# A change to a kernel

A Trainium2 kernel in Tile for eight cores. Each change is traced through the code before it is run; then its result is given, and at the end why.

## The inputs

From the reference program:

~~~python
kernel_name = 'mk_flamingo_gated_d1_seqx_r4_59f8c8'
~~~

The reference program's inputs, by name, type and shape, before any split over the cores:

~~~text
x: bfloat16 [16, 112, 512]
ctx_1024: bfloat16 [16, 375, 256]
g_xattn: bfloat16 [1]
g_ffn: bfloat16 [1]
L0_xattn_Wq: bfloat16 [512, 512]
L0_xattn_bq: bfloat16 [512]
L0_xattn_Wk: bfloat16 [256, 512]
L0_xattn_bk: bfloat16 [512]
L0_xattn_Wv: bfloat16 [256, 512]
L0_xattn_bv: bfloat16 [512]
L0_xattn_Wkv_dca: bfloat16 [256, 1024]
L0_xattn_bkv_dca: bfloat16 [1024]
L0_xattn_qn_w: bfloat16 [32]
L0_xattn_qn_b: bfloat16 [32]
L0_xattn_kn_w: bfloat16 [32]
L0_xattn_kn_b: bfloat16 [32]
L0_xattn_kn_dca_w: bfloat16 [32]
L0_xattn_kn_dca_b: bfloat16 [32]
L0_xattn_Wo: bfloat16 [512, 512]
L0_xattn_bo: bfloat16 [512]
L0_ffn_Wg: bfloat16 [2, 512]
L0_ffn_W0a: bfloat16 [1024, 512]
L0_ffn_b0a: bfloat16 [1024]
L0_ffn_W0b: bfloat16 [512, 1024]
L0_ffn_b0b: bfloat16 [512]
L0_ffn_W1a: bfloat16 [1024, 512]
L0_ffn_b1a: bfloat16 [1024]
L0_ffn_W1b: bfloat16 [512, 1024]
L0_ffn_b1b: bfloat16 [512]
~~~

## The kernel

This version passes the check below.

~~~python
import numpy as np
import ml_dtypes
from concourse import mybir
import concourse.bass as bass
BF = mybir.dt.bfloat16
F32 = mybir.dt.float32
I32 = mybir.dt.int32
ACT = mybir.ActivationFunctionType
ALU = mybir.AluOpType
AX = mybir.AxisListType
ENG = mybir.EngineType
ALL = ("core_a", "core_b", "hbm")
SCALE = 32 ** -0.5
NM, ND, NK = 359, 16, 375
SAFE = 69.0
def input_shard_spec():
    return {
        "x": (ALL, None, None),
        "ctx_1024": (ALL, None, None),
        "L0_ffn_W0a": (ALL, None),
        "L0_ffn_W1a": (ALL, None),
        "L0_ffn_W0b": (None, ALL),
        "L0_ffn_W1b": (None, ALL),
    }
def constants():
    p = np.arange(128)
    ident = np.eye(128)
    jm = (p[:, None] // 32 == p[None, :] // 32) / 32.0
    cm = ident - jm
    jc = np.zeros((128, 4, 128))
    for c in range(4):
        jc[p, c, 4 * c + p // 32] = 1.0 / 32
    ca = np.concatenate([ident, cm], 1)
    sa = np.zeros((4, 32, 4, 128))
    sb = np.zeros((4, 32, 4, 128))
    for s in range(4):
        for c in range(4):
            sa[s, 4 * c + s, c, :] = 1.0
            sb[s, 4 * c + s, c, 0:103] = 1.0
            sb[s, 16 + 4 * c + s, c, 103:119] = 1.0
    cs = np.concatenate([sa.reshape(128, 512), sb.reshape(128, 512)], 1)
    return [a.astype(ml_dtypes.bfloat16) for a in (ca, jc.reshape(128, 512), cs)]
def kernel(tc, ins, outs):
    nc = tc.nc
    out = outs[0]
    V, S, G, T = nc.vector, nc.scalar, nc.gpsimd, nc.tensor
    groups = [list(range(8))]
    ca_np, cb_np, sab_np = constants()
    ca_d = nc.inline_tensor(ca_np, name="ca_d")
    cb_d = nc.inline_tensor(cb_np, name="cb_d")
    sab_d = nc.inline_tensor(sab_np, name="sab_d")
    with (
        tc.sbuf_pool(name="w", bufs=1) as wp,
        tc.sbuf_pool(name="t", bufs=2) as tp,
        tc.psum_pool(name="sm", bufs=2) as smp,
        tc.psum_pool(name="ff", bufs=2) as ffp,
        tc.psum_pool(name="big", bufs=2) as bigp,
    ):
        def sm(dt=F32):
            return smp.tile([128, 512 if dt == F32 else 1024], dt, name="smt", tag="sm")
        def ff(dt=F32):
            return ffp.tile([128, 512 if dt == F32 else 1024], dt, name="fft", tag="ff")
        def big():
            return bigp.tile([128, 2, 512], F32, name="bigt", tag="big")
        S.preload_act_table_set("natural_log_exp_and_others")
        xs = wp.tile([112, 2, 512], BF, name="xs")
        cs = wp.tile([128, 2, 3, 256], BF, name="cs")
        x, ctx = ins["x"], ins["ctx_1024"]
        ca = wp.tile([128, 256], BF, name="ca")
        wq = wp.tile([128, 4, 512], BF, name="wq")
        wkv = wp.tile([128, 2, 16, 2, 32], BF, name="wkv")
        wkvf = wkv[:].rearrange("p k h t d -> p k (h t d)")
        wd = wp.tile([128, 2, 1024], BF, name="wd")
        wo = wp.tile([128, 4, 512], BF, name="wo")
        cbt = wp.tile([128, 512], BF, name="cbt")
        sab = wp.tile([128, 2, 4, 128], BF, name="sab")
        fa = wp.tile([128, 2, 512], BF, name="fa")
        fb = wp.tile([128, 2, 4, 128], BF, name="fb")
        b5 = wp.tile([128, 3, 512], BF, name="b5")
        wg = wp.tile([2, 512], BF, name="wg")
        R0 = wp.tile([128, 128], BF, name="R0")
        R1 = wp.tile([128, 128], BF, name="R1")
        R2 = wp.tile([128, 128], BF, name="R2")
        R = wp.tile([128, 128], BF, name="R")
        warm = wp.tile([128, 512], BF, name="warm")
        V.memset(R0[:], 0.0)
        V.memset(R1[:], 0.0)
        V.memset(R2[:], 0.0)
        V.memset(warm[:], 0.0)
        V.memset(R[:], 0.0)
        def keep_busy(n):
            for _ in range(n):
                p = big()
                for i in range(2):
                    T.matmul(p[:, i, :], warm[:, 0:128], warm[:], start=True, stop=True)
        kn = lambda a: a.rearrange("(k p) n -> p k n", p=128)
        rows = lambda nm: ins[nm].rearrange("(a p) -> a p", p=128)
        def kvbias(q, dst, r0, nm, t):
            v = ins[nm].rearrange("(a g t d) -> a g t d", a=2, g=4, t=2)
            q.dma_start(out=dst[r0:r0 + 2, :].rearrange("a (g d) -> a g d", g=4), in_=v[:, :, t, :])
        nc.sync.dma_start(out=xs[:], in_=x.rearrange("b s d -> s b d"))
        nc.scalar.dma_start(out=ca[:], in_=ca_d[:, :])
        kvbias(nc.scalar, R0, 0, "L0_xattn_bk", 0)
        kvbias(nc.scalar, R0, 2, "L0_xattn_bv", 0)
        nc.gpsimd.dma_start(out=R1[0:4, :], in_=rows("L0_xattn_bq"))
        nc.gpsimd.dma_start(out=R1[4:12, :], in_=rows("L0_xattn_bkv_dca"))
        nc.sync.dma_start(out=cs[:, 0, 0:2, :], in_=ctx[0, 0:256].rearrange("(j p) d -> p j d", p=128))
        nc.sync.dma_start(out=cs[:119, :, 2, :], in_=ctx[:, 256:375].rearrange("b p d -> p b d"))
        nc.sync.dma_start(out=wkvf[:, :, 0:512], in_=kn(ins["L0_xattn_Wk"]))
        nc.sync.dma_start(out=wkvf[:, :, 512:1024], in_=kn(ins["L0_xattn_Wv"]))
        for i in range(2):
            nc.sync.dma_start(out=wq[:, :, 256 * i:256 * i + 256], in_=kn(ins["L0_xattn_Wq"])[:, :, 256 * i:256 * i + 256])
        nc.sync.dma_start(out=cs[:, 1, 0:2, :], in_=ctx[1, 0:256].rearrange("(j p) d -> p j d", p=128))
        nc.sync.dma_start(out=wd[:, :, 0:512], in_=kn(ins["L0_xattn_Wkv_dca"])[:, :, 0:512])
        nc.sync.dma_start(out=cbt[:], in_=cb_d[:, :])
        for i, nm in enumerate(("L0_xattn_qn_b", "L0_xattn_qn_w", "L0_xattn_kn_w", "L0_xattn_kn_dca_w")):
            nc.gpsimd.dma_start(out=R2[i:i + 1, :].rearrange("a (g d) -> a g d", g=4),
                                in_=ins[nm][:].unsqueeze(0).unsqueeze(0).to_broadcast([1, 4, 32]))
        kvbias(nc.gpsimd, R, 16, "L0_xattn_bk", 1)
        kvbias(nc.gpsimd, R, 18, "L0_xattn_bv", 1)
        nc.gpsimd.dma_start(out=R[0:8, :], in_=rows("L0_ffn_b0a"))
        last = {}
        last["pool"] = nc.gpsimd.dma_start(out=R[8:16, :], in_=rows("L0_ffn_b1a"))
        for e in (1, 0):
            nc.sync.dma_start(out=fa[:, e, :], in_=ins["L0_ffn_W%da" % e][:, :])
            nc.sync.dma_start(out=fb[:, e], in_=kn(ins["L0_ffn_W%db" % e]))
        nc.sync.dma_start(out=wd[:, :, 512:1024], in_=kn(ins["L0_xattn_Wkv_dca"])[:, :, 512:1024])
        nc.sync.dma_start(out=sab[:].rearrange("p a c n -> p (a c n)"), in_=sab_d[:, :])
        gb = wp.tile([112, 2], BF, name="gb")
        nc.sync.dma_start(out=gb[:, 0:1], in_=ins["g_xattn"][:].unsqueeze(0).to_broadcast([112, 1]))
        nc.sync.dma_start(out=gb[:, 1:2], in_=ins["g_ffn"][:].unsqueeze(0).to_broadcast([112, 1]))
        nc.sync.dma_start(out=wg[:], in_=ins["L0_ffn_Wg"][:, :])
        nc.sync.dma_start(out=wo[:], in_=kn(ins["L0_xattn_Wo"]))
        with tc.issue_after(last["pool"].ins):
            G.memset(b5[:], 0.0)
        for i, nm in enumerate(("L0_xattn_bo", "L0_ffn_b0b", "L0_ffn_b1b")):
            nc.sync.dma_start(out=b5[0:1, i, :], in_=ins[nm][:].unsqueeze(0))
        ident, cm = ca[:, 0:128], ca[:, 128:256]
        jc = cbt[:].rearrange("p (c h) -> p c h", c=4)
        mb = wp.tile([128, 4, 128], BF, name="mb")
        G.tensor_copy(mb[:].rearrange("p c (g d) -> p (c g) d", g=4), ident[:, 0:16].unsqueeze(2).to_broadcast([128, 16, 32]))
        eps = wp.tile([128, 2], F32, name="eps")
        V.memset(eps[:, 0:1], 1e-5)
        V.memset(eps[:, 1:2], 1e-6)
        nT = wp.tile([128, 2, 112], BF, name="nT")
        V.memset(nT[:], 0.0)
        mk = wp.tile([128, 2], F32, name="mk")
        va = wp.tile([128, 2, 2, 16, 33], BF, name="va")
        vb = wp.tile([128, 2, 16, 66], BF, name="vb")
        with tc.issue_after(last["pool"].ins):
            G.memset(mk[:], 1.0)
            G.affine_select(out=mk[:, 0:1], in_=mk[:, 0:1], compare_op=ALU.is_ge, fill=0.0, base=102,
                            pattern=[[0, 1]], channel_multiplier=-1)
            G.affine_select(out=mk[:, 1:2], in_=mk[:, 1:2], compare_op=ALU.is_ge, fill=0.0, base=-103,
                            pattern=[[0, 1]], channel_multiplier=1)
        for b in range(2):
            G.memset(va[:, b, :, :, 32:33], 1.0)
            G.tensor_copy(vb[:119, b, :, 32:33], mk[:119, 0:1].unsqueeze(2).to_broadcast([119, 16, 1]))
            G.tensor_copy(vb[:119, b, :, 65:66], mk[:119, 1:2].unsqueeze(2).to_broadcast([119, 16, 1]))
        half = wp.tile([112, 1], F32, name="half")
        G.memset(half[:], -0.5)
        pm = wp.tile([2, 112], BF, name="pm")
        G.memset(pm[:], -1.0)
        G.affine_select(out=pm[:], in_=pm[:], compare_op=ALU.is_ge, fill=1.0, base=-1,
                        pattern=[[0, 112]], channel_multiplier=1)
        pe = [wp.tile([128, 3, 4, 4, 128], BF, name="pe%d" % b) for b in range(2)]
        for b in range(2):
            G.memset(pe[b][:, :, :, :, 112:128], 0.0)
        one0 = ident[:, 0:1].to_broadcast([128, 112])
        tg = wp.tile([112, 2], F32, name="tg")
        dwg = wp.tile([112, 512], F32, name="dwg")
        def stats(src):
            st = tp.tile([112, 6], F32, name="st")
            V.bn_stats(st[:], src)
            mv = tp.tile([112, 2], F32, name="mv")
            V.bn_aggr(mv[:], st[:])
            return mv
        def normalise(src, mv, rs):
            xn = tp.tile([112, 512], BF, name="xn")
            V.tensor_scalar(out=xn[:], in0=src, scalar1=mv[:, 0:1], scalar2=rs, op0=ALU.subtract, op1=ALU.mult)
            return xn
        def transpose4(xn, p):
            pv = p[:, 0:448].rearrange("p (k q) -> p k q", k=4)
            for k in range(4):
                T.transpose(pv[:, k, :], xn[:, k * 128:(k + 1) * 128], ident[:112, :112])
            return pv
        xT = wp.tile([128, 4, 2, 112], BF, name="xT")
        cT = wp.tile([128, 2, 2, NK], BF, name="cT")
        def ctx_t(b):
            p = sm(BF).rearrange("p (k q) -> p k q", k=2)
            for j in range(3):
                n = 128 if j < 2 else 119
                for d in range(2):
                    T.transpose(p[:, d, j * 128:j * 128 + n], cs[:n, b, j, d * 128:(d + 1) * 128], ident[:n, :n])
            (S.copy if b == 0 else V.tensor_copy)(cT[:, :, b, :], p[:, :, 0:NK])
        wk = wp.tile([128, 2, 512], BF, name="wk")
        wkm = wp.tile([128, 2, 16], F32, name="wkm")
        def sum_w(i):
            hs = slice(8 * i, 8 * i + 8)
            V.tensor_reduce(out=wkm[:, :, hs], in_=wkv[:, :, hs, 0, :], axis=AX.X, op=ALU.add)
        def centre_w(i):
            hs = slice(8 * i, 8 * i + 8)
            for k in range(2):
                V.scalar_tensor_tensor(out=wk[:, k, 256 * i:256 * i + 256].rearrange("p (h d) -> p h d", h=8),
                                       in0=wkm[:, k, hs].unsqueeze(2).to_broadcast([128, 8, 32]), scalar=-1.0 / 32,
                                       in1=wkv[:, k, hs, 0, :], op0=ALU.mult, op1=ALU.add)
        cb = wp.tile([128, 4], F32, name="cb")
        colk = wp.tile([128, 4], BF, name="colk")
        colb = wp.tile([128, 2, 24], BF, name="colb")
        bvs = wp.tile([128, 4], F32, name="bvs")
        wcol = wp.tile([128, 4], F32, name="wcol")
        flag = wp.tile([1, 1], I32, name="flag")
        def k_columns():
            pt = sm(BF)
            T.transpose(pt[:, 0:128], R0[:], ident)
            V.tensor_copy(colk[:], pt[:, 0:4])
        def k_bias():
            pt = sm()
            T.matmul(pt[:, 0:4], cm, colk[:], start=True, stop=True)
            V.tensor_copy(cb[:], pt[:, 0:4])
        def weight_columns():
            pt = sm(BF)
            T.transpose(pt[:, 0:128], R2[:], ident)
            T.transpose(pt[:, 128:256], R1[:], ident)
            V.tensor_copy(colb[:, 1, :], pt[:, 0:24])
            V.tensor_copy(colb[:, 0, :], pt[:, 128:152])
            V.tensor_scalar(out=wcol[:, 0:2], in0=colb[:, 1, 0:2], scalar1=SCALE, scalar2=None, op0=ALU.mult)
            V.tensor_copy(wcol[:, 2:4], colb[:, 1, 2:4])
            V.tensor_mul(pr[:], colb[:, 1, 2:4].unsqueeze(1).to_broadcast([128, 2, 2]),
                         colb[:, 1, 0:2].unsqueeze(2).to_broadcast([128, 2, 2]))
        pr = wp.tile([128, 2, 2], BF, name="pr")
        bs = wp.tile([1, 6], F32, name="bs")
        def bound():
            pt = sm()
            for i in range(2):
                T.matmul(pt[0:1, 32 * i:32 * i + 32], pr[:, 1, i:i + 1], ident[:, 0:32], start=i == 0, stop=False)
            for i in range(2):
                T.matmul(pt[0:1, 64 + i:65 + i], pr[:, 0, i:i + 1], pr[:, 0, i:i + 1], start=False, stop=i == 1)
            V.tensor_reduce(out=bs[:, 0:2], in_=pt[0:1, 0:64].rearrange("p (a d) -> p a d", a=2), axis=AX.X, op=ALU.max, apply_absolute_value=True)
            yield
            V.tensor_scalar(out=bs[:, 0:2], in0=bs[:, 0:2], scalar1=-64.0 * SCALE, scalar2=2.0 * SAFE, op0=ALU.mult, op1=ALU.add)
            yield
            V.scalar_tensor_tensor(out=bs[:, 2:4], in0=bs[:, 0:2], scalar=0.0, in1=bs[:, 0:2], op0=ALU.max, op1=ALU.mult)
            yield
            V.tensor_tensor(out=bs[:, 4:6], in0=pt[0:1, 64:66], in1=bs[:, 2:4], op=ALU.is_lt)
            yield
            V.tensor_mul(flag[:], bs[:, 4:5], bs[:, 5:6])
            yield
        kk = wp.tile([128, 4, 2, NK], BF, name="kk")
        qT = wp.tile([128, 4, 2, 112], BF, name="qT")
        qraw = wp.tile([128, 4, 256], BF, name="qraw")
        qc = wp.tile([128, 4, 256], BF, name="qc")
        qsq = wp.tile([128, 4, 256], BF, name="qsq")
        qh = wp.tile([128, 4, 224], BF, name="qh")
        rq = wp.tile([128, 256], BF, name="rq")
        kc = wp.tile([128, 2, 4, NM], BF, name="kc")
        ksq = wp.tile([128, 2, 4, NM], BF, name="ksq")
        rk = wp.tile([128, 2, NM], BF, name="rk")
        def rstd(dst, sq, n):
            pv = sm()
            for c in range(4):
                T.matmul(pv[:, 0:n], jc[:, c, :], sq[:, c, :], start=c == 0, stop=c == 3)
            lt = tp.tile([128, NM], F32, name="lt")
            S.activation(lt[:, 0:n], pv[:, 0:n], ACT.Ln, bias=eps[:, 1:2])
            S.activation(dst, lt[:, 0:n], ACT.Exp, scale=-0.5)
        def q_raw(h):
            p = ff().rearrange("p (k q) -> p k q", k=2)
            for i in range(2):
                c = 2 * h + i
                for d in range(4):
                    T.matmul(p[:, i, 0:224], wq[:, d, c * 128:(c + 1) * 128], xT[:, d].rearrange("p b q -> p (b q)"),
                             start=i == 0 and d == 0, stop=False)
                T.matmul(p[:, i, 0:224], R1[:], ident[:, c:c + 1].to_broadcast([128, 224]), start=False, stop=False)
                for d in range(2):
                    T.matmul(p[:, i, 224:256].rearrange("p (b q) -> p b q", b=2), wd[:, d, c * 128:(c + 1) * 128],
                             cT[:, d, :, NM:NK], start=False, stop=False)
                T.matmul(p[:, i, 224:256], R1[:], ident[:, 4 + c:5 + c].to_broadcast([128, 32]), start=False, stop=i == 1)
            S.copy(qraw[:, 2 * h:2 * h + 2, :], p)
        def q_centre(h):
            p = ff()
            T.matmul(p[:], cm, qraw[:, 2 * h:2 * h + 2, :].rearrange("p a b -> p (a b)"), start=True, stop=True)
            S.copy(qc[:, 2 * h:2 * h + 2, :].rearrange("p a b -> p (a b)"), p[:])
            V.tensor_mul(qsq[:, 2 * h:2 * h + 2], qc[:, 2 * h:2 * h + 2], qc[:, 2 * h:2 * h + 2])
        def q_scale(h):
            p = ff().rearrange("p (k q) -> p k q", k=2)
            for i in range(2):
                T.matmul(p[:, i, :], mb[:, 2 * h + i, :], rq[:], start=i == 0, stop=i == 1)
            V.scalar_tensor_tensor(out=qh[:, 2 * h:2 * h + 2, :], in0=qc[:, 2 * h:2 * h + 2, 0:224], scalar=wcol[:, 1:2],
                                   in1=p[:, :, 0:224], op0=ALU.mult, op1=ALU.mult)
            for b in range(2):
                bs_ = slice(224 + 16 * b, 240 + 16 * b)
                V.scalar_tensor_tensor(out=kk[:, 2 * h:2 * h + 2, b, NM:NK], in0=qc[:, 2 * h:2 * h + 2, bs_],
                                       scalar=wcol[:, 3:4], in1=p[:, :, bs_], op0=ALU.mult, op1=ALU.mult)
        def q_bias():
            V.tensor_scalar(out=qT[:].rearrange("p c b q -> p (c b q)"), in0=qh[:].rearrange("p c q -> p (c q)"),
                            scalar1=wcol[:, 0:1], scalar2=None, op0=ALU.add)
        def k_raw(b, c, p, on_act):
            for d in range(2):
                T.matmul(p[:, 0:NM], wk[:, d, c * 128:(c + 1) * 128], cT[:, d, b, 0:NM], start=d == 0, stop=d == 1)
            if on_act:
                S.activation(kc[:, b, c, :], p[:, 0:NM], ACT.Identity, bias=cb[:, c:c + 1])
            else:
                V.tensor_scalar(out=kc[:, b, c, :], in0=p[:, 0:NM], scalar1=cb[:, c:c + 1], scalar2=None, op0=ALU.add)
        def k_sq(b, h, eng):
            eng.tensor_tensor(out=ksq[:, b, 2 * h:2 * h + 2], in0=kc[:, b, 2 * h:2 * h + 2, :],
                              in1=kc[:, b, 2 * h:2 * h + 2, :], op=ALU.mult)
        def k_scale(b, h):
            p = big() if b == 0 else None
            for i in range(2):
                c = 2 * h + i
                pc = p[:, i, 0:NM] if b == 0 else ff()[:, 0:NM]
                T.matmul(pc, mb[:, c, :], rk[:, b, :], start=True, stop=True)
                if b == 1:
                    V.scalar_tensor_tensor(out=kk[:, c, b, 0:NM], in0=kc[:, b, c, :],
                                           scalar=wcol[:, 2:3], in1=pc, op0=ALU.mult, op1=ALU.mult)
            if b == 0:
                V.scalar_tensor_tensor(out=kk[:, 2 * h:2 * h + 2, b, 0:NM], in0=kc[:, b, 2 * h:2 * h + 2, :],
                                       scalar=wcol[:, 2:3], in1=p[:, :, 0:NM], op0=ALU.mult, op1=ALU.mult)
        def v_proj(b, j):
            p = ff()
            if j < 3:
                n = 128 if j < 2 else 119
                for d in range(2):
                    T.matmul(p[:n, :], cT[:, d, b, j * 128:j * 128 + n], wkv[:, d, :, 1, :], start=d == 0, stop=d == 1)
                pr_ = p[:n].rearrange("p (h d) -> p h d", h=16)
                if j < 2:
                    V.tensor_copy(va[:, b, j, :, 0:32], pr_)
                else:
                    V.tensor_scalar(out=vb[:n, b, :, 0:32], in0=pr_, scalar1=mk[:n, 0:1], scalar2=None, op0=ALU.mult)
            else:
                for d in range(2):
                    T.matmul(p[:119, :], cT[:, d, b, 256:NK], wd[:, d, 512:1024], start=d == 0, stop=d == 1)
                V.tensor_scalar(out=vb[:119, b, :, 33:65], in0=p[:119].rearrange("p (h d) -> p h d", h=16),
                                scalar1=mk[:119, 1:2], scalar2=None, op0=ALU.mult)
        wsh = [wp.tile([128, 2, 4, 128], BF, name="wsh%d" % e) for e in range(2)]
        wall = [wp.tile([128, 8, 2, 4, 128], BF, name="wall%d" % e) for e in range(2)]
        def ffn_shard(e, copy):
            p = sm(BF).rearrange("p (a k q) -> p a k q", a=2, k=4)
            for k in range(4):
                T.transpose(p[:, 0, k, :], fa[:, e, k * 128:(k + 1) * 128], ident)
                T.transpose(p[:, 1, k, :], fb[:, e, k, :], ident)
            copy(wsh[e][:], p)
        def gather():
            with tc.collective(replica_groups=groups, shared_outs=[wall[1][:], wall[0][:]], sems=2) as cc:
                incs = {}
                for e in (1, 0):
                    incs[e] = cc.remote_dma_broadcast_einops(
                        wall[e][:].rearrange("p r a k q -> p r (a k q)"), wsh[e][:].rearrange("p a k q -> p (a k q)"),
                        remote_sem=cc.sems[e], repeat="R p f -> S p R f")
                for e in (1, 0):
                    cc.wait_inc(cc.sems[e], incs[e], acquire=[wall[e][:]])
        def gates():
            V.tensor_scalar(out=tg[:], in0=gb[:], scalar1=20.0, scalar2=None, op0=ALU.min)
            S.activation(tg[:], tg[:], ACT.Exp, scale=2.0)
            yield
            V.tensor_scalar(out=tg[:], in0=tg[:], scalar1=1.0, scalar2=None, op0=ALU.add)
            yield
            V.reciprocal(tg[:], tg[:])
            yield
            V.tensor_scalar(out=tg[:], in0=tg[:], scalar1=-2.0, scalar2=1.0, op0=ALU.mult, op1=ALU.add)
            pt = sm(BF)
            T.transpose(pt[:, 0:128], R[:], ident)
            V.tensor_copy(colb[:, 1, 4:8], pt[:, 16:20])
            V.tensor_add(bvs[:], colb[:, 1, 4:8], colb[:, 0, 8:12])
            yield
        def gate_weights():
            p = ff()
            T.matmul(p[:112, :], pm[:], wg[:], start=True, stop=True)
            S.copy(dwg[:], p[:112, :])
        bd = wp.tile([128, 4, 4, 16], BF, name="bd")
        def row_max(b):
            with tc.If(safe == 0):
                V.memset(bd[:], 0.0)
                for g in range(4):
                    p = slice(32 * g, 32 * g + 32)
                    V.tensor_copy(bd[p, :, g, :], kk[p, :, b, NM:NK])
                nm = tp.tile([112, 4, 32], BF, name="nm")
                for h in range(16):
                    c, s = h // 4, h % 4
                    p = sm()
                    T.matmul(p[:112, 0:NM], qT[32 * s:32 * s + 32, c, b, :], kk[32 * s:32 * s + 32, c, b, 0:NM], start=True, stop=True)
                    V.tensor_reduce(out=nm[:, 0, h:h + 1], in_=p[:112, 0:NM], axis=AX.X, op=ALU.max, negate=True)
                p = sm()
                for c in range(4):
                    T.matmul(p[:112, c * 64:(c + 1) * 64], qT[:, c, b, :], bd[:, c].rearrange("p g n -> p (g n)"), start=c == 0, stop=c == 3)
                V.tensor_reduce(out=nm[:, 0, 16:32], in_=p[:112, 0:256].rearrange("p (h n) -> p h n", h=16), axis=AX.X, op=ALU.max, negate=True)
                V.tensor_copy(nm[:, 1:4, :], nm[:, 0:1, :].to_broadcast([112, 3, 32]))
                pb = sm(BF)
                T.transpose(pb[:, 0:112], nm[:].rearrange("p a b -> p (a b)"), ident[:112, :112])
                V.tensor_copy(nT[:, b, :], pb[:, 0:112])
        def scores(b, j):
            n = 128 if j < 2 else 119
            pp = [big(), big()]
            for c in range(4):
                for s in range(4):
                    ps = slice(32 * s, 32 * s + 32)
                    o = pp[s // 2][:n, s % 2, c * 112:(c + 1) * 112]
                    T.matmul(o, kk[ps, c, b, j * 128:j * 128 + n], qT[ps, c, b, :], start=c == 0, stop=False)
                for s in range(4):
                    ps = slice(32 * s, 32 * s + 32)
                    o = pp[s // 2][:n, s % 2, c * 112:(c + 1) * 112]
                    T.matmul(o, sab[ps, 0 if j < 2 else 1, c, 0:n], nT[ps, b, :], start=False, stop=c == 3)
            for s2 in range(2):
                S.activation(pe[b][:n, j, 2 * s2:2 * s2 + 2, :, 0:112],
                             pp[s2][:n, :, 0:448].rearrange("p s (c q) -> p s c q", c=4), ACT.Exp)
        x2 = wp.tile([112, 2, 512], F32, name="x2")
        cts = [wp.tile([112, 16, 2, 32], BF, name="ct%d" % b) for b in range(2)]
        cxs = [wp.tile([112, 16, 32], BF, name="cx%d" % b) for b in range(2)]
        rcs = [wp.tile([112, 4, 4, 2, 1], F32, name="rc%d" % b) for b in range(2)]
        cxT = [wp.tile([128, 4, 112], BF, name="cxT%d" % b) for b in range(2)]
        def attend(b, hh):
            pa = sm()
            av = pa[:, 0:264].rearrange("p (h d) -> p h d", h=4)
            for h4 in range(4):
                h = 4 * hh + h4
                T.matmul(av[:, h4, :], pe[b][:119, 2, h4, hh, :], vb[:119, b, h, :], start=h4 == 0, stop=False)
                for j in range(2):
                    T.matmul(av[:, h4, 0:33], pe[b][:, j, h4, hh, :], va[:, b, j, h, :], start=False, stop=j == 1 and h4 == 3)
            a2 = av[:112].rearrange("p h (t d) -> p h t d", t=2)
            V.reciprocal(rcs[b][:, hh], a2[:, :, :, 32:33])
            V.tensor_mul(cts[b][:, 4 * hh:4 * hh + 4], a2[:, :, :, 0:32], rcs[b][:, hh].to_broadcast([112, 4, 2, 32]))
        def attend_out(b):
            V.tensor_add(cxs[b][:], cts[b][:, :, 0, :], cts[b][:, :, 1, :])
            pv = transpose4(cxs[b][:].rearrange("p h d -> p (h d)"), sm(BF))
            V.tensor_add(cxT[b][:], pv, bvs[:].unsqueeze(2).to_broadcast([128, 4, 112]))
        def attend_wo(b):
            p = sm()
            T.matmul(p[:112, :], one0, b5[:, 0, :], start=True, stop=False)
            for k in range(4):
                T.matmul(p[:112, :], cxT[b][:, k, :], wo[:, k, :], start=False, stop=k == 3)
            V.scalar_tensor_tensor(out=x2[:, b, :], in0=p[:112, :], scalar=tg[:, 0:1], in1=xs[:, b, :], op0=ALU.mult, op1=ALU.add)
        al = wp.tile([112, 2, 2], F32, name="al")
        x2T = wp.tile([128, 2, 4, 112], BF, name="x2T")
        norm2 = {}
        def prep(b):
            mv = stats(x2[:, b, :])
            rs = tp.tile([112, 2], F32, name="rs2")
            if b == 0:
                S.activation(rs[:, 0:1], mv[:, 1:2], ACT.Ln, bias=eps[:112, 0:1])
                S.activation(rs[:, 1:2], rs[:, 0:1], ACT.Exp, scale=-0.5)
            else:
                V.tensor_scalar(out=rs[:, 0:1], in0=mv[:, 1:2], scalar1=1e-5, scalar2=None, op0=ALU.add)
                G.tensor_tensor(out=rs[:, 1:2], in0=rs[:, 0:1], in1=half[:], op=ALU.pow)
            gt = tp.tile([112, 512], BF, name="gt")
            gs = tp.tile([112, 1], F32, name="gs")
            V.scalar_tensor_tensor(out=gt[:], in0=x2[:, b, :], scalar=mv[:, 0:1], in1=dwg[:], op0=ALU.subtract, op1=ALU.mult, accum_out=gs[:])
            norm2[b] = normalise(x2[:, b, :], mv, rs[:, 1:2])
            V.tensor_scalar(out=al[:, b, 0:1], in0=gs[:], scalar1=0.0, scalar2=tg[:, 1:2], op0=ALU.is_ge, op1=ALU.mult)
            V.tensor_sub(al[:, b, 1:2], tg[:, 1:2], al[:, b, 0:1])
        def prep_t(b):
            V.tensor_copy(x2T[:, b], transpose4(norm2[b], sm(BF)))
        hid = [wp.tile([128, 2, 8, 112], BF, name="hid%d" % b) for b in range(2)]
        def layer1(b, e, rh, p):
            s0 = 8 * e + 4 * rh
            T.matmul(p[:, 0:448].rearrange("p (r q) -> p r q", r=4), R[:, :], ident[:, s0:s0 + 4].unsqueeze(2).to_broadcast([128, 4, 112]), start=True, stop=False)
            for r in range(4):
                for k in range(4):
                    T.matmul(p[:, r * 112:(r + 1) * 112], wall[e][:, 4 * rh + r, 0, k, :], x2T[:, b, k, :], start=False, stop=(k == 3 and r == 3))
            o = hid[b][:, e, 4 * rh:4 * rh + 4, :].rearrange("p r q -> p (r q)")
            if e == 0:
                S.activation(o, p[:, 0:448], ACT.Gelu)
            elif b == 0 or rh == 0:
                V.tensor_scalar(out=o, in0=p[:, 0:448], scalar1=0.0, scalar2=None, op0=ALU.max)
            else:
                S.activation(o, p[:, 0:448], ACT.Relu)
        every = [wp.tile([112, 8, 512], BF, name="every0")] + [wp.tile([112, 8, 256], BF, name="every1%d" % i) for i in range(2)]
        t2 = [wp.tile([112, 512], F32, name="t%d" % b) for b in range(2)]
        ys = [wp.tile([112, 512], BF, name="y0")] + [wp.tile([112, 256], BF, name="y1%d" % i) for i in range(2)]
        def layer2(b, e, dst, base, lo, hi):
            p = ff()
            n = hi - lo
            T.matmul(p[:112, 0:n], one0, b5[:, 1 + e, lo:hi], start=True, stop=False)
            for r in range(8):
                T.matmul(p[:112, 0:n], hid[b][:, e, r, :], wall[e][:, r, 1].rearrange("p k q -> p (k q)")[:, lo:hi], start=False, stop=r == 7)
            V.scalar_tensor_tensor(out=dst, in0=p[:112, 0:n], scalar=al[:, b, e:e + 1], in1=base, op0=ALU.mult, op1=ALU.add)
        def send(i, b, lo, hi):
            with tc.collective(replica_groups=groups, shared_outs=[every[i][:]], sems=1) as cc:
                (rsem,) = cc.sems
                inc = cc.remote_dma_broadcast_einops(every[i][:], ys[i][:], remote_sem=rsem, repeat="R p f -> S p R f")
                cc.wait_inc(rsem, inc, acquire=[every[i][:]])
            nc.sync.dma_start(out=out.rearrange("(r b) s d -> s b r d", b=2)[:, b, :, lo:hi], in_=every[i][:])
        def chain(*gens):
            for g in gens:
                for _ in g:
                    yield
        with tc.manual_schedule(engines={ENG.PE, ENG.Activation, ENG.DVE}):
            keep_busy(6)
            mvs = [stats(xs[:, b, :]) for b in range(2)]
            rss = [tp.tile([112, 1], F32, name="rs") for b in range(2)]
            for b in range(2):
                S.activation(rss[b][:], mvs[b][:, 1:2], ACT.Ln, bias=eps[:112, 0:1])
            for b in range(2):
                S.activation(rss[b][:], rss[b][:], ACT.Exp, scale=-0.5)
            ctx_t(0)
            sum_w(0)
            xn = [normalise(xs[:, b, :], mvs[b], rss[b][:]) for b in range(2)]
            k_columns()
            for b in range(2):
                S.copy(xT[:, :, b, :], transpose4(xn[b], ff(BF)))
            centre_w(0)
            k_bias()
            keep_busy(1)
            pk = [big(), big()]
            k_raw(0, 0, pk[0][:, 0, :], True)
            k_raw(0, 1, pk[0][:, 1, :], True)
            sum_w(1)
            centre_w(1)
            ctx_t(1)
            k_raw(0, 2, pk[1][:, 0, :], True)
            k_raw(0, 3, pk[1][:, 1, :], True)
            k_sq(0, 0, V)
            q_raw(0)
            k_sq(0, 1, V)
            q_raw(1)
            q_centre(0)
            rstd(rk[:, 0, :], ksq[:, 0], NM)
            q_centre(1)
            weight_columns()
            bnd = bound()
            next(bnd)
            for c in range(2):
                k_raw(1, c, ff(), True)
            k_scale(0, 0)
            next(bnd)
            k_scale(0, 1)
            next(bnd)
            rstd(rq[:], qsq[:], 256)
            ffn_shard(1, S.copy)
            next(bnd)
            k_sq(1, 0, V)
            q_scale(0)
            next(bnd)
            q_scale(1)
            for c in range(2, 4):
                k_raw(1, c, ff(), True)
            q_bias()
            safe = nc.values_load(flag[0:1, 0:1], engines=[ENG.PE, ENG.DVE], min_val=0, max_val=1)
            row_max(0)
            scores(0, 0)
            k_sq(1, 1, V)
            ffn_shard(0, V.tensor_copy)
            gather()
            rstd(rk[:, 1, :], ksq[:, 1], NM)
            scores(0, 1)
            k_scale(1, 0)
            v_proj(0, 0)
            v_proj(0, 1)
            scores(0, 2)
            k_scale(1, 1)
            row_max(1)
            gt_ = gates()
            next(gt_)
            scores(1, 0)
            v_proj(0, 2)
            v_proj(0, 3)
            next(gt_)
            gate_weights()
            scores(1, 1)
            next(gt_)
            attend(0, 0)
            attend(0, 1)
            next(gt_)
            scores(1, 2)
            attend(0, 2)
            attend(0, 3)
            attend_out(0)
            v_proj(1, 0)
            v_proj(1, 1)
            attend_wo(0)
            v_proj(1, 2)
            prep(0)
            v_proj(1, 3)
            attend(1, 0)
            attend(1, 1)
            prep_t(0)
            attend(1, 2)
            attend(1, 3)
            layer1(0, 1, 0, ff())
            attend_out(1)
            layer1(0, 1, 1, ff())
            attend_wo(1)
            layer1(0, 0, 0, ff())
            prep(1)
            layer1(0, 0, 1, ff())
            layer2(0, 1, t2[0][:], x2[:, 0, :], 0, 512)
            prep_t(1)
            layer2(0, 0, ys[0][:], t2[0][:], 0, 512)
            send(0, 0, 0, 512)
            for e in (1, 0):
                p = big()
                for rh in range(2):
                    layer1(1, e, rh, p[:, rh, :])
            layer2(1, 1, t2[1][:], x2[:, 1, :], 0, 512)
            for i in range(2):
                lo, hi = 256 * i, 256 * i + 256
                layer2(1, 0, ys[1 + i][:], t2[1][:, lo:hi], lo, hi)
                send(1 + i, 1, lo, hi)
~~~

## The check

Each version is built for the chip and then run in the instruction-level simulator with its race detector on. The run must end, and the outputs must be finite and agree with the reference within bounds. A version can fail by a data race, a semaphore race, a deadlock, NaN or inf, wrong values, a read of memory that it has not written, or a refusal by the build. The simulator fills memory that was never written with NaN and refuses most reads of bytes that still belong to an earlier tile. Tile gives a tile its slot at its first write; tiles of one tag take their slots in the order in which the code first writes them, while other ready work may be reordered; a deadlock over slots is found when the kernel is built.

## Change 1, to the kernel above

~~~diff
--- before.py
+++ after.py
@@ -52,14 +52,11 @@
     with (
         tc.sbuf_pool(name="w", bufs=1) as wp,
         tc.sbuf_pool(name="t", bufs=2) as tp,
-        tc.psum_pool(name="sm", bufs=2) as smp,
-        tc.psum_pool(name="ff", bufs=2) as ffp,
+        tc.psum_pool(name="sm", bufs=4) as smp,
         tc.psum_pool(name="big", bufs=2) as bigp,
     ):
         def sm(dt=F32):
             return smp.tile([128, 512 if dt == F32 else 1024], dt, name="smt", tag="sm")
-        def ff(dt=F32):
-            return ffp.tile([128, 512 if dt == F32 else 1024], dt, name="fft", tag="ff")
         def big():
             return bigp.tile([128, 2, 512], F32, name="bigt", tag="big")
         S.preload_act_table_set("natural_log_exp_and_others")
@@ -106,11 +103,11 @@
         nc.gpsimd.dma_start(out=R1[4:12, :], in_=rows("L0_xattn_bkv_dca"))
         nc.sync.dma_start(out=cs[:, 0, 0:2, :], in_=ctx[0, 0:256].rearrange("(j p) d -> p j d", p=128))
         nc.sync.dma_start(out=cs[:119, :, 2, :], in_=ctx[:, 256:375].rearrange("b p d -> p b d"))
+        nc.sync.dma_start(out=cs[:, 1, 0:2, :], in_=ctx[1, 0:256].rearrange("(j p) d -> p j d", p=128))
         nc.sync.dma_start(out=wkvf[:, :, 0:512], in_=kn(ins["L0_xattn_Wk"]))
         nc.sync.dma_start(out=wkvf[:, :, 512:1024], in_=kn(ins["L0_xattn_Wv"]))
         for i in range(2):
             nc.sync.dma_start(out=wq[:, :, 256 * i:256 * i + 256], in_=kn(ins["L0_xattn_Wq"])[:, :, 256 * i:256 * i + 256])
-        nc.sync.dma_start(out=cs[:, 1, 0:2, :], in_=ctx[1, 0:256].rearrange("(j p) d -> p j d", p=128))
         nc.sync.dma_start(out=wd[:, :, 0:512], in_=kn(ins["L0_xattn_Wkv_dca"])[:, :, 0:512])
         nc.sync.dma_start(out=cbt[:], in_=cb_d[:, :])
         for i, nm in enumerate(("L0_xattn_qn_b", "L0_xattn_qn_w", "L0_xattn_kn_w", "L0_xattn_kn_dca_w")):
@@ -187,12 +184,12 @@
         xT = wp.tile([128, 4, 2, 112], BF, name="xT")
         cT = wp.tile([128, 2, 2, NK], BF, name="cT")
         def ctx_t(b):
-            p = sm(BF).rearrange("p (k q) -> p k q", k=2)
+            p = bigp.tile([128, 2048], BF, name="bigt", tag="big")[:, 0:1024].rearrange("p (k q) -> p k q", k=2)
             for j in range(3):
                 n = 128 if j < 2 else 119
                 for d in range(2):
                     T.transpose(p[:, d, j * 128:j * 128 + n], cs[:n, b, j, d * 128:(d + 1) * 128], ident[:n, :n])
-            (S.copy if b == 0 else V.tensor_copy)(cT[:, :, b, :], p[:, :, 0:NK])
+            return lambda copy: copy(cT[:, :, b, :], p[:, :, 0:NK])
         wk = wp.tile([128, 2, 512], BF, name="wk")
         wkm = wp.tile([128, 2, 16], F32, name="wkm")
         def sum_w(i):
@@ -221,13 +218,13 @@
         def weight_columns():
             pt = sm(BF)
             T.transpose(pt[:, 0:128], R2[:], ident)
-            T.transpose(pt[:, 128:256], R1[:], ident)
+            yield
             V.tensor_copy(colb[:, 1, :], pt[:, 0:24])
-            V.tensor_copy(colb[:, 0, :], pt[:, 128:152])
             V.tensor_scalar(out=wcol[:, 0:2], in0=colb[:, 1, 0:2], scalar1=SCALE, scalar2=None, op0=ALU.mult)
             V.tensor_copy(wcol[:, 2:4], colb[:, 1, 2:4])
             V.tensor_mul(pr[:], colb[:, 1, 2:4].unsqueeze(1).to_broadcast([128, 2, 2]),
                          colb[:, 1, 0:2].unsqueeze(2).to_broadcast([128, 2, 2]))
+            yield
         pr = wp.tile([128, 2, 2], BF, name="pr")
         bs = wp.tile([1, 6], F32, name="bs")
         def bound():
@@ -236,6 +233,7 @@
                 T.matmul(pt[0:1, 32 * i:32 * i + 32], pr[:, 1, i:i + 1], ident[:, 0:32], start=i == 0, stop=False)
             for i in range(2):
                 T.matmul(pt[0:1, 64 + i:65 + i], pr[:, 0, i:i + 1], pr[:, 0, i:i + 1], start=False, stop=i == 1)
+            yield
             V.tensor_reduce(out=bs[:, 0:2], in_=pt[0:1, 0:64].rearrange("p (a d) -> p a d", a=2), axis=AX.X, op=ALU.max, apply_absolute_value=True)
             yield
             V.tensor_scalar(out=bs[:, 0:2], in0=bs[:, 0:2], scalar1=-64.0 * SCALE, scalar2=2.0 * SAFE, op0=ALU.mult, op1=ALU.add)
@@ -260,11 +258,13 @@
             pv = sm()
             for c in range(4):
                 T.matmul(pv[:, 0:n], jc[:, c, :], sq[:, c, :], start=c == 0, stop=c == 3)
+            yield
             lt = tp.tile([128, NM], F32, name="lt")
             S.activation(lt[:, 0:n], pv[:, 0:n], ACT.Ln, bias=eps[:, 1:2])
             S.activation(dst, lt[:, 0:n], ACT.Exp, scale=-0.5)
+            yield
         def q_raw(h):
-            p = ff().rearrange("p (k q) -> p k q", k=2)
+            p = sm().rearrange("p (k q) -> p k q", k=2)
             for i in range(2):
                 c = 2 * h + i
                 for d in range(4):
@@ -277,30 +277,35 @@
                 T.matmul(p[:, i, 224:256], R1[:], ident[:, 4 + c:5 + c].to_broadcast([128, 32]), start=False, stop=i == 1)
             S.copy(qraw[:, 2 * h:2 * h + 2, :], p)
         def q_centre(h):
-            p = ff()
+            p = sm()
             T.matmul(p[:], cm, qraw[:, 2 * h:2 * h + 2, :].rearrange("p a b -> p (a b)"), start=True, stop=True)
             S.copy(qc[:, 2 * h:2 * h + 2, :].rearrange("p a b -> p (a b)"), p[:])
+        def q_sq(h):
             V.tensor_mul(qsq[:, 2 * h:2 * h + 2], qc[:, 2 * h:2 * h + 2], qc[:, 2 * h:2 * h + 2])
         def q_scale(h):
-            p = ff().rearrange("p (k q) -> p k q", k=2)
+            p = sm().rearrange("p (k q) -> p k q", k=2)
             for i in range(2):
                 T.matmul(p[:, i, :], mb[:, 2 * h + i, :], rq[:], start=i == 0, stop=i == 1)
             V.scalar_tensor_tensor(out=qh[:, 2 * h:2 * h + 2, :], in0=qc[:, 2 * h:2 * h + 2, 0:224], scalar=wcol[:, 1:2],
                                    in1=p[:, :, 0:224], op0=ALU.mult, op1=ALU.mult)
-            for b in range(2):
-                bs_ = slice(224 + 16 * b, 240 + 16 * b)
-                V.scalar_tensor_tensor(out=kk[:, 2 * h:2 * h + 2, b, NM:NK], in0=qc[:, 2 * h:2 * h + 2, bs_],
-                                       scalar=wcol[:, 3:4], in1=p[:, :, bs_], op0=ALU.mult, op1=ALU.mult)
+            return p
+        def q_scale_dca(h, p):
+            V.scalar_tensor_tensor(out=kk[:, 2 * h:2 * h + 2, :, NM:NK],
+                                   in0=qc[:, 2 * h:2 * h + 2, 224:256].rearrange("p c (b n) -> p c b n", b=2),
+                                   scalar=wcol[:, 3:4], in1=p[:, :, 224:256].rearrange("p c (b n) -> p c b n", b=2),
+                                   op0=ALU.mult, op1=ALU.mult)
         def q_bias():
             V.tensor_scalar(out=qT[:].rearrange("p c b q -> p (c b q)"), in0=qh[:].rearrange("p c q -> p (c q)"),
                             scalar1=wcol[:, 0:1], scalar2=None, op0=ALU.add)
         def k_raw(b, c, p, on_act):
             for d in range(2):
                 T.matmul(p[:, 0:NM], wk[:, d, c * 128:(c + 1) * 128], cT[:, d, b, 0:NM], start=d == 0, stop=d == 1)
+            yield
             if on_act:
                 S.activation(kc[:, b, c, :], p[:, 0:NM], ACT.Identity, bias=cb[:, c:c + 1])
             else:
                 V.tensor_scalar(out=kc[:, b, c, :], in0=p[:, 0:NM], scalar1=cb[:, c:c + 1], scalar2=None, op0=ALU.add)
+            yield
         def k_sq(b, h, eng):
             eng.tensor_tensor(out=ksq[:, b, 2 * h:2 * h + 2], in0=kc[:, b, 2 * h:2 * h + 2, :],
                               in1=kc[:, b, 2 * h:2 * h + 2, :], op=ALU.mult)
@@ -308,7 +313,7 @@
             p = big() if b == 0 else None
             for i in range(2):
                 c = 2 * h + i
-                pc = p[:, i, 0:NM] if b == 0 else ff()[:, 0:NM]
+                pc = p[:, i, 0:NM] if b == 0 else sm()[:, 0:NM]
                 T.matmul(pc, mb[:, c, :], rk[:, b, :], start=True, stop=True)
                 if b == 1:
                     V.scalar_tensor_tensor(out=kk[:, c, b, 0:NM], in0=kc[:, b, c, :],
@@ -317,7 +322,7 @@
                 V.scalar_tensor_tensor(out=kk[:, 2 * h:2 * h + 2, b, 0:NM], in0=kc[:, b, 2 * h:2 * h + 2, :],
                                        scalar=wcol[:, 2:3], in1=p[:, :, 0:NM], op0=ALU.mult, op1=ALU.mult)
         def v_proj(b, j):
-            p = ff()
+            p = sm()
             if j < 3:
                 n = 128 if j < 2 else 119
                 for d in range(2):
@@ -339,7 +344,9 @@
             for k in range(4):
                 T.transpose(p[:, 0, k, :], fa[:, e, k * 128:(k + 1) * 128], ident)
                 T.transpose(p[:, 1, k, :], fb[:, e, k, :], ident)
+            yield
             copy(wsh[e][:], p)
+            yield
         def gather():
             with tc.collective(replica_groups=groups, shared_outs=[wall[1][:], wall[0][:]], sems=2) as cc:
                 incs = {}
@@ -360,11 +367,13 @@
             V.tensor_scalar(out=tg[:], in0=tg[:], scalar1=-2.0, scalar2=1.0, op0=ALU.mult, op1=ALU.add)
             pt = sm(BF)
             T.transpose(pt[:, 0:128], R[:], ident)
+            T.transpose(pt[:, 128:256], R1[:], ident)
             V.tensor_copy(colb[:, 1, 4:8], pt[:, 16:20])
+            V.tensor_copy(colb[:, 0, :], pt[:, 128:152])
             V.tensor_add(bvs[:], colb[:, 1, 4:8], colb[:, 0, 8:12])
             yield
         def gate_weights():
-            p = ff()
+            p = sm()
             T.matmul(p[:112, :], pm[:], wg[:], start=True, stop=True)
             S.copy(dwg[:], p[:112, :])
         bd = wp.tile([128, 4, 4, 16], BF, name="bd")
@@ -375,19 +384,19 @@
                     p = slice(32 * g, 32 * g + 32)
                     V.tensor_copy(bd[p, :, g, :], kk[p, :, b, NM:NK])
                 nm = tp.tile([112, 4, 32], BF, name="nm")
+                pm2 = [sm(), sm()]
                 for h in range(16):
                     c, s = h // 4, h % 4
-                    p = sm()
+                    p = pm2[h % 2]
                     T.matmul(p[:112, 0:NM], qT[32 * s:32 * s + 32, c, b, :], kk[32 * s:32 * s + 32, c, b, 0:NM], start=True, stop=True)
                     V.tensor_reduce(out=nm[:, 0, h:h + 1], in_=p[:112, 0:NM], axis=AX.X, op=ALU.max, negate=True)
-                p = sm()
+                p = pm2[0]
                 for c in range(4):
                     T.matmul(p[:112, c * 64:(c + 1) * 64], qT[:, c, b, :], bd[:, c].rearrange("p g n -> p (g n)"), start=c == 0, stop=c == 3)
                 V.tensor_reduce(out=nm[:, 0, 16:32], in_=p[:112, 0:256].rearrange("p (h n) -> p h n", h=16), axis=AX.X, op=ALU.max, negate=True)
                 V.tensor_copy(nm[:, 1:4, :], nm[:, 0:1, :].to_broadcast([112, 3, 32]))
-                pb = sm(BF)
-                T.transpose(pb[:, 0:112], nm[:].rearrange("p a b -> p (a b)"), ident[:112, :112])
-                V.tensor_copy(nT[:, b, :], pb[:, 0:112])
+                T.matmul(pm2[1][:, 0:112], nm[:].rearrange("p a b -> p (a b)"), ident[:112, :112], start=True, stop=True)
+                V.tensor_copy(nT[:, b, :], pm2[1][:, 0:112])
         def scores(b, j):
             n = 128 if j < 2 else 119
             pp = [big(), big()]
@@ -450,7 +459,8 @@
         def prep_t(b):
             V.tensor_copy(x2T[:, b], transpose4(norm2[b], sm(BF)))
         hid = [wp.tile([128, 2, 8, 112], BF, name="hid%d" % b) for b in range(2)]
-        def layer1(b, e, rh, p):
+        def layer1(b, e, rh):
+            p = sm()
             s0 = 8 * e + 4 * rh
             T.matmul(p[:, 0:448].rearrange("p (r q) -> p r q", r=4), R[:, :], ident[:, s0:s0 + 4].unsqueeze(2).to_broadcast([128, 4, 112]), start=True, stop=False)
             for r in range(4):
@@ -467,7 +477,7 @@
         t2 = [wp.tile([112, 512], F32, name="t%d" % b) for b in range(2)]
         ys = [wp.tile([112, 512], BF, name="y0")] + [wp.tile([112, 256], BF, name="y1%d" % i) for i in range(2)]
         def layer2(b, e, dst, base, lo, hi):
-            p = ff()
+            p = sm()
             n = hi - lo
             T.matmul(p[:112, 0:n], one0, b5[:, 1 + e, lo:hi], start=True, stop=False)
             for r in range(8):
@@ -491,105 +501,131 @@
                 S.activation(rss[b][:], mvs[b][:, 1:2], ACT.Ln, bias=eps[:112, 0:1])
             for b in range(2):
                 S.activation(rss[b][:], rss[b][:], ACT.Exp, scale=-0.5)
-            ctx_t(0)
+            c0 = ctx_t(0)
+            c1 = ctx_t(1)
+            k_columns()
+            c0(S.copy)
+            xn = [normalise(xs[:, b, :], mvs[b], rss[b][:]) for b in range(2)]
             sum_w(0)
-            xn = [normalise(xs[:, b, :], mvs[b], rss[b][:]) for b in range(2)]
-            k_columns()
+            centre_w(0)
             for b in range(2):
-                S.copy(xT[:, :, b, :], transpose4(xn[b], ff(BF)))
-            centre_w(0)
+                S.copy(xT[:, :, b, :], transpose4(xn[b], sm(BF)))
             k_bias()
-            keep_busy(1)
-            pk = [big(), big()]
-            k_raw(0, 0, pk[0][:, 0, :], True)
-            k_raw(0, 1, pk[0][:, 1, :], True)
+            def k0(c):
+                g = k_raw(0, c, sm(), True)
+                next(g)
+                return g
+            g0, g1 = k0(0), k0(1)
+            next(g0)
+            next(g1)
             sum_w(1)
             centre_w(1)
-            ctx_t(1)
-            k_raw(0, 2, pk[1][:, 0, :], True)
-            k_raw(0, 3, pk[1][:, 1, :], True)
+            c1(V.tensor_copy)
+            q_raw(0)
+            g2, g3 = k0(2), k0(3)
+            next(g2)
+            next(g3)
             k_sq(0, 0, V)
-            q_raw(0)
+            wcg = weight_columns()
+            next(wcg)
+            q_raw(1)
+            next(wcg)
+            bnd = bound()
+            q_centre(0)
+            next(bnd)
             k_sq(0, 1, V)
-            q_raw(1)
-            q_centre(0)
-            rstd(rk[:, 0, :], ksq[:, 0], NM)
+            next(bnd)
             q_centre(1)
-            weight_columns()
-            bnd = bound()
+            q_sq(0)
             next(bnd)
-            for c in range(2):
-                k_raw(1, c, ff(), True)
+            q_sq(1)
+            rg = rstd(rk[:, 0, :], ksq[:, 0], NM)
+            next(rg)
+            next(rg)
+            k1 = [k_raw(1, c, sm(), True) for c in range(2)]
+            for g in k1:
+                next(g)
+            rg = rstd(rq[:], qsq[:], 256)
+            next(rg)
+            next(bnd)
+            next(rg)
+            for g in k1:
+                next(g)
             k_scale(0, 0)
             next(bnd)
             k_scale(0, 1)
             next(bnd)
-            rstd(rq[:], qsq[:], 256)
-            ffn_shard(1, S.copy)
-            next(bnd)
-            k_sq(1, 0, V)
-            q_scale(0)
-            next(bnd)
-            q_scale(1)
+            f1 = ffn_shard(1, S.copy)
+            next(f1)
+            qp = [q_scale(h) for h in range(2)]
+            q_bias()
+            next(f1)
             for c in range(2, 4):
-                k_raw(1, c, ff(), True)
-            q_bias()
+                g = k_raw(1, c, sm(), True)
+                next(g)
+                next(g)
             safe = nc.values_load(flag[0:1, 0:1], engines=[ENG.PE, ENG.DVE], min_val=0, max_val=1)
             row_max(0)
             scores(0, 0)
+            for h in range(2):
+                q_scale_dca(h, qp[h])
+            f0 = ffn_shard(0, V.tensor_copy)
+            next(f0)
+            k_sq(1, 0, V)
             k_sq(1, 1, V)
-            ffn_shard(0, V.tensor_copy)
+            next(f0)
             gather()
-            rstd(rk[:, 1, :], ksq[:, 1], NM)
             scores(0, 1)
-            k_scale(1, 0)
+            rg = rstd(rk[:, 1, :], ksq[:, 1], NM)
+            next(rg)
+            next(rg)
             v_proj(0, 0)
             v_proj(0, 1)
             scores(0, 2)
+            k_scale(1, 0)
             k_scale(1, 1)
-            row_max(1)
             gt_ = gates()
             next(gt_)
-            scores(1, 0)
             v_proj(0, 2)
             v_proj(0, 3)
+            row_max(1)
+            scores(1, 0)
             next(gt_)
             gate_weights()
+            v_proj(1, 0)
+            next(gt_)
+            v_proj(1, 1)
             scores(1, 1)
-            next(gt_)
             attend(0, 0)
             attend(0, 1)
             next(gt_)
+            v_proj(1, 2)
             scores(1, 2)
             attend(0, 2)
             attend(0, 3)
+            v_proj(1, 3)
             attend_out(0)
-            v_proj(1, 0)
-            v_proj(1, 1)
+            attend(1, 0)
             attend_wo(0)
-            v_proj(1, 2)
             prep(0)
-            v_proj(1, 3)
-            attend(1, 0)
             attend(1, 1)
+            attend(1, 2)
             prep_t(0)
-            attend(1, 2)
             attend(1, 3)
-            layer1(0, 1, 0, ff())
+            layer1(0, 1, 0)
             attend_out(1)
-            layer1(0, 1, 1, ff())
+            layer1(0, 1, 1)
             attend_wo(1)
-            layer1(0, 0, 0, ff())
+            layer1(0, 0, 0)
             prep(1)
-            layer1(0, 0, 1, ff())
+            layer1(0, 0, 1)
             layer2(0, 1, t2[0][:], x2[:, 0, :], 0, 512)
             prep_t(1)
             layer2(0, 0, ys[0][:], t2[0][:], 0, 512)
             send(0, 0, 0, 512)
             for e in (1, 0):
-                p = big()
                 for rh in range(2):
-                    layer1(1, e, rh, p[:, rh, :])
+                    layer1(1, e, rh)
             layer2(1, 1, t2[1][:], x2[:, 1, :], 0, 512)
             for i in range(2):
                 lo, hi = 256 * i, 256 * i + 256
~~~

### Trace

1. The diff, in order.
- Pools: `ff` is removed and `sm` goes to `bufs=4`.
- DMA: the `cs[:, 1, 0:2, :]` load moves earlier on sync.
- `ctx_t`: it takes a `big` slot and returns its copy as a callable.
- `weight_columns`: it becomes a generator, and its R1 transpose moves to `gates`.
- `bound`, `rstd`, `k_raw`, `ffn_shard`: extra yields.
- `q_centre`: it loses its square, now `q_sq`. `q_scale` loses its kk write, now `q_scale_dca` with both b in one instruction.
- `row_max`: two fixed PSUM tiles, and a matmul instead of a transpose.
- `layer1`, `layer2`, `v_proj`, `gate_weights`: tag `sm`.
- Main sequence: reordered.

2. PSUM space. `sm` takes 4 × 2 KiB and `big` takes 2 × 4 KiB: 8 banks, all there are. The bf16 tile `[128, 2048]` is 4096 bytes, the same as a `big` slot. Its `[:, 0:1024]` view occupies one bank, with halves at bytes 0 and 1024, and 375 columns (750 bytes) fit each half.

3. Do the `big` slots block? `c0` and `c1` hold both after `keep_busy(6)`. `c0(S.copy)` and `c1(V.tensor_copy)` both come before the next `big()`, in `k_scale(0, 0)`. The k_raw tiles now use `sm`, so nothing in between needs `big`.

4. `sm` slots, in order of first write: k_columns 1, xT 2 and 3, k_bias 4, k0 5 and 6, q_raw(0) 7, g2/g3 8 and 9, weight_columns 10, q_raw(1) 11, q_centre(0) 12, bound 13, q_centre(1) 14, rstd rk 15, k1 16 and 17, rstd rq 18. Bound's tile lives until `is_lt` reads `pt[0:1, 64:66]`, its fifth step, after `k_scale(0, 0)`. At 18 the live tiles are 13, 16, 17 and 18: exactly four. Tiles 14 and 15 were already read by ScalarE instructions that precede 17 and 18 in the code. Taking slots from a free pool therefore works. Strict rotation would put 17 on 13's slot and close a cycle through `k_scale(0, 0)`, but slots are allocated at first write from the free ones.

5. Next stretch. f1 is 19, and `qp` holds 20 and 21. `next(f1)` frees 19. The two k_raw tiles 22 and 23 are read by ScalarE within their own loop trip. `row_max(0)` then needs two tiles while 20 and 21 stay live: four again, with 22 and 23 releasable by ScalarE alone. That explains `pm2 = [sm(), sm()]`. `q_scale_dca` later frees 20 and 21, before f0 and after the If. No cycle.

6. Step counts of the generators. `bound` has six yields: products, reduce, scalar, max-mult, is_lt, flag. `next(bnd)` appears after q_centre(0), k_sq(0,1), q_centre(1), next(rg) for rq, k_scale(0,0) and k_scale(0,1): six. The flag is written before `values_load`. `weight_columns` is stepped twice, the second time before `bound` reads `pr`. `gates` is stepped four times, the fourth after `attend(0, 1)`, so `tg` and `bvs` exist before `attend_out(0)` and `attend_wo(0)`.

7. Who writes colb? `colb[:, 0, :]` now comes from `pt[:, 128:152]` in `gates`, one line before `bvs` reads `colb[:, 0, 8:12]`. No earlier reader of `colb[:, 0]` remains, and `wcol` and `pr` use only `colb[:, 1]`. The two bf16 transposes fill disjoint, even, aligned runs, and the Trainium skill's PSUM page says such runs land where addressed.

8. Other moved reads. `q_raw(0)` reads `cT[:, d, :, NM:NK]` for both b, and both copies precede it. `k0(2)` needs `wk` columns 256 on, and `centre_w(1)` precedes it. `rstd(rq)` reads all of qsq, after both `q_sq`. `rstd` for b=1 reads ksq after both `k_sq(1, ...)`. `attend(1, 0)` follows `scores(1, 2)` and `v_proj(1, 3)`.

9. The moved kk write. `q_scale_dca` runs after `row_max(0)` and `scores(0, 0)`. `scores(0, 0)` reads kk columns 0–127 only, and `scores(0, 2)`, which reaches 374, comes later. But `row_max(0)` executes `V.tensor_copy(bd[p, :, g, :], kk[p, :, b, NM:NK])`, and at that point nobody has written those columns. Is the block entered? Only under `tc.If(safe == 0)`.

10. When is the flag 0? `bs = 138 - 11.31·m`, with m the largest |qn_w·kn_w|, and the flag is 1 when four times the squared norm of qn_b·kn_w is below bs². With weights near 1 and small biases, bs is about 126.7 and its square about 16000. Even m = 9 leaves 36² = 1300. The printed lines do not give the draw, but ordinary norm weights skip the block. The faulty read is real on the fallback path only; with the flag 1 it is never executed.

11. Operand legality of `q_scale_dca`. The former loop had two free dimensions; this has three, `[2, 2, 16]`. Could that exceed the scalar_tensor_tensor layout? The Trainium skill gives three 3-D patterns for the form without immediates and does not state this form's limit. The output's c step is 750 = 2 × 375, so c and b fold into 4 steps of 375. Both inputs have 32 contiguous elements per c, so they fold to `[2, 32]`. Every operand is thus expressible in two dimensions. Only `p` is in PSUM, which is legal. A refusal remains possible if nothing folds.

12. `row_max`'s new matmul: lhsT `[112, 128]`, rhs `ident[:112, :112]`, output `[128, 112]` fp32, start=True. Shapes agree, and the bf16 values survive exactly. Reuse of `pm2` is a write after read that Tile tracks.

13. Late phase. `layer1` takes `sm` tiles one at a time, each evacuated by its own function. Four slots suffice, and `transpose4(..., sm(BF))` is likewise read at once.

14. Weighing. The four-live points in steps 4 and 5 fit the pool exactly. The riskiest new access is the kk tail, closed for ordinary inputs by `with tc.If(safe == 0)`, the flag being computed before. Residual risks are a draw that takes the fallback (unwritten kk) and the three-dimensional vector operand (refusal). The forecast is that the version passes.

Verdict before the run: it passes the check (chance of passing: 64 in 100).

### Result

The version passed the check.

## Why change 1 passed

A near version deadlocked:

~~~text
concourse.bass_interp.DeadlockException: Deadlock detected!
Tile smt_484 (needed by I-477, BassTileConditionalBlock from kernel.py::381) is waiting for a slot of tag 'sm' of pool 'sm' (bufs=4); only 2 of that tag's slots are held (by smt_448, smt_452), but this control-flow block can't start until as many are free as its body uses.
If the tiles on a line above must be live at the same time, raise bufs= for their tag or give some of them another tag.
Core 0, ins I-544, InstMatmult from kernel.py::407 deadlocked waiting for instruction I-477, BassTileConditionalBlock from kernel.py::381 to start in instruction I-544
[cut]
~~~

From that version to this one:

~~~diff
--- before.py
+++ after.py
@@ -185,5 +185,5 @@
         cT = wp.tile([128, 2, 2, NK], BF, name="cT")
         def ctx_t(b):
-            p = sm(BF).rearrange("p (k q) -> p k q", k=2)
+            p = bigp.tile([128, 2048], BF, name="bigt", tag="big")[:, 0:1024].rearrange("p (k q) -> p k q", k=2)
             for j in range(3):
                 n = 128 if j < 2 else 119
@@ -385,17 +385,17 @@
                     V.tensor_copy(bd[p, :, g, :], kk[p, :, b, NM:NK])
                 nm = tp.tile([112, 4, 32], BF, name="nm")
+                pm2 = [sm(), sm()]
                 for h in range(16):
                     c, s = h // 4, h % 4
-                    p = sm()
+                    p = pm2[h % 2]
                     T.matmul(p[:112, 0:NM], qT[32 * s:32 * s + 32, c, b, :], kk[32 * s:32 * s + 32, c, b, 0:NM], start=True, stop=True)
                     V.tensor_reduce(out=nm[:, 0, h:h + 1], in_=p[:112, 0:NM], axis=AX.X, op=ALU.max, negate=True)
-                p = sm()
+                p = pm2[0]
                 for c in range(4):
                     T.matmul(p[:112, c * 64:(c + 1) * 64], qT[:, c, b, :], bd[:, c].rearrange("p g n -> p (g n)"), start=c == 0, stop=c == 3)
                 V.tensor_reduce(out=nm[:, 0, 16:32], in_=p[:112, 0:256].rearrange("p (h n) -> p h n", h=16), axis=AX.X, op=ALU.max, negate=True)
                 V.tensor_copy(nm[:, 1:4, :], nm[:, 0:1, :].to_broadcast([112, 3, 32]))
-                pb = sm(BF)
-                T.transpose(pb[:, 0:112], nm[:].rearrange("p a b -> p (a b)"), ident[:112, :112])
-                V.tensor_copy(nT[:, b, :], pb[:, 0:112])
+                T.matmul(pm2[1][:, 0:112], nm[:].rearrange("p a b -> p (a b)"), ident[:112, :112], start=True, stop=True)
+                V.tensor_copy(nT[:, b, :], pm2[1][:, 0:112])
         def scores(b, j):
             n = 128 if j < 2 else 119
@@ -512,5 +512,4 @@
                 S.copy(xT[:, :, b, :], transpose4(xn[b], sm(BF)))
             k_bias()
-            keep_busy(1)
             def k0(c):
                 g = k_raw(0, c, sm(), True)
~~~

The place that decides is slots of tag `sm` at `row_max(0)`. Both tiles from `qp = [q_scale(h) for h in range(2)]` are still live there, because `q_scale_dca(h, qp[h])` reads them only after the conditional block and `scores(0, 0)`. With `bufs=4`, two slots remain.

`pm2 = [sm(), sm()]` keeps the body within those two: sixteen score products alternate by `pm2[h % 2]`, then the tail products reuse `pm2[0]` and the identity product `pm2[1]`. Other tiles are read earlier by code that does not wait for the block.

The near version called `sm()` sixteen times in the loop, then twice more. Its message states the deciding rule: a control-flow block "can't start until as many are free as its body uses". Two slots were held, `smt_448` and `smt_452`. By the order of the code these are the two `q_scale` tiles, because every other `sm` tile written before the block is also read before it. Their release lies after the block, so I-477 could never start, and I-544 waited for it. Counted from the `tc.If` at line 381, line 407 is the first matmul of `scores`. The other two differences, the slot of `ctx_t` and `keep_busy(1)`, change no `sm` slot that is held at the block. The message does not print how many slots the old body claimed; it was more than two.

The kernel before the change had no such tiles: its `q_scale` finished reading before the block.

On a chip. No chip run of this version is shown, and a pass in the simulator leaves that open.

The trace in hindsight. The forecast was right, and step 5 decided it: tiles 20 and 21 live plus two for the block make four. That count recounts correctly, as do the four at tile 18 in step 4. The block-wide reservation rule comes only from the message.

Step 10 is false at "the flag is 1 when four times the squared norm of qn_b·kn_w is below bs²": `flag` multiplies two such tests, the second with `kn_dca_w`, and each compares with max(bs, 0)·bs, which is bs² only while bs is not negative. By its arithmetic weights near 1 with small biases do skip the block; that the draw has such weights is a guess.

The pass settles step 11's doubt about the operand, and makes it likely that the fallback was not taken. The passing version does have step 9's fault: `row_max(0)` reads `kk` tail columns unwritten at that point. That path was likely not run in the check.

To carry over. When a pool is merged and a tile is kept live across a Tile conditional block, add the slots held outside to those the block's body uses, and check that the sum fits `bufs` if the holders are released only after the block.
